# A change to a kernel

A Trainium2 kernel in raw Bass for eight cores. Each change is traced through the code before it is run; then its result is given, and at the end why.

## The inputs

From the reference program:

~~~python
kernel_name = 'mk_seq_postln_d1_jaxref_1024_2b0b7f'
~~~

The reference program's inputs, by name, type and shape, before any split over the cores:

~~~text
L0_attn_x: float32 [4, 4096, 1024]
L0_attn_W_in: float32 [1024, 3072]
L0_attn_b_in: float32 [3072]
L0_attn_k0: float32 [1, 1024, 128]
L0_attn_k1: float32 [1, 1024, 128]
L0_attn_gamma: float32 [1024]
L0_attn_beta: float32 [1024]
L0_attn_W_out: float32 [1024, 1024]
L0_attn_b_out: float32 [1024]
L0_ffn_norm1_w: float32 [1024]
L0_ffn_w1: float32 [4096, 1024]
L0_ffn_act_scale: float32 [1]
L0_ffn_act_bias: float32 [1]
L0_ffn_norm2_w: float32 [4096]
L0_ffn_w2: float32 [1024, 4096]
~~~

## The kernel

This version passes the check below. Parts that the changes do not touch are left out, as marked.

~~~python
import numpy as np
import ml_dtypes
import concourse.bass as bass
import concourse.mybir as mybir
# ... lines 5 to 12 stand in the diff
BFnp = ml_dtypes.bfloat16
D = 1024
OPROJ = 3072
HID = 4096
KS = 128
TILE = 128
NHALO = 2
NT = 16
NALL = NHALO + NT
NW1T = HID // TILE
NW2T = D // TILE
NWELEM = float(HID * D)
# ... lines 25 to 28 left out
def _phase_pair(phase_int, sgn):
    P = np.mod(phase_int, 256).astype(np.int64)
    S = np.asarray(sgn, np.float64).copy()
    quarter = (P % 64 == 0)
    v0 = np.select([P == 0, P == 64, P == 128, P == 192], [0.0, 1.0, 0.0, -1.0])
    S = np.where(quarter, S * v0, S)
    P = np.where(quarter, 64, P)
    return P.astype(np.float32), S.astype(np.float32)
def _host_consts():
# ... lines 38 to 41 left out
    def put(name, phase, sgn):
        P, S = _phase_pair(phase, np.broadcast_to(np.asarray(sgn, np.float64),
                                                  P0.shape))
        c["P_" + name] = P
        c["SGN_" + name] = S
# ... lines 47 to 92 left out
_DMA_LANES = {"DS": 12, "DQ": 6}
_SEMS = (("T", "V", "S", "Q")
         + tuple(f"DS{i}" for i in range(_DMA_LANES["DS"]))
         + tuple(f"DQ{i}" for i in range(_DMA_LANES["DQ"])))
_OWNER = {"T": "tensor", "V": "vector", "S": "scalar", "Q": "gpsimd"}
class Sch:
    def __init__(self):
        self.ops = {e: [] for e in _ENGS}
        self.cnt = {s: 0 for s in _SEMS}
        self.dma_rr = {"DS": 0, "DQ": 0}
    @staticmethod
    def _flat(deps):
        out = []
        def rec(d):
            if not d:
                return
            if isinstance(d, tuple) and len(d) == 2 and isinstance(d[0], str):
                out.append(d)
                return
            for x in d:
# ... lines 113 to 120 stand in the diff
                inc = {"tensor": "T", "vector": "V", "scalar": "S",
                       "gpsimd": "Q", "sync": None}[eng]
        tok = None
        if inc:
            if inc in _DMA_LANES:
                lane = self.dma_rr[inc]
                self.dma_rr[inc] = (lane + 1) % _DMA_LANES[inc]
                sem = f"{inc}{lane}"
                if self.cnt[sem] > 0:
                    deps = deps + ((sem, self.cnt[sem]),)
                self.cnt[sem] += 16
                tok = (sem, self.cnt[sem])
                self.ops[eng].append((fn, deps, sem))
                return tok
            self.cnt[inc] += 1
            tok = (inc, self.cnt[inc])
        self.ops[eng].append((fn, deps, inc))
        return tok
    def barrier(self):
        return tuple((s, v) for s, v in self.cnt.items() if v > 0)
    def replay(self, eng_name, e, sems):
# ... lines 142 to 148 stand in the diff
                    waited[s] = v
            inst = fn(e)
            if inc:
                assert inst is not None
                if inc.startswith("D"):
                    inst.then_inc(sems[inc], 16)
                else:
                    e.maybe_drain_then_inc((sems[inc], 1), fusable=True)
class Arena:
    def __init__(self, nc):
        self.nc = nc
        self.base = (nc.sbuf_base + 31) // 32 * 32
# ... lines 161 to 163 left out
    def alloc(self, name, shape, dtype):
# ... lines 165 to 167 left out
        assert self.cur <= self.total, \
# ... lines 169 to 171 left out
    def push(self):
        self.marks.append(self.cur)
    def pop(self):
        self.cur = self.marks.pop()
def build_nc():
# ... lines 177 to 181 left out
    x_own = din("x_own", [NT * TILE, D])
    x_halo = din("x_halo", [NHALO * TILE, D])
    hm = din("hm", [128, NHALO])
# ... lines 185 to 193 left out
    w1 = din("w1", [HID, D])
    as_i = din("as_i", [1, 1])
    ab_i = din("ab_i", [1, 1])
    nw2_r = din("nw2_r", [1, HID])
    w2 = din("w2", [D, HID])
    for cn, cs, _sd, cdd in _CONST_SPECS:
        din("c_" + cn, cs, cdd)
    out_d = nc.dram_tensor("out", [NT * TILE, D], F32, kind="ExternalOutput").ap()
    taps_d = {}
    for tname, _bk, tshape, tdt in _TAPS:
        taps_d[tname] = nc.dram_tensor(tname, tshape, tdt, kind="ExternalOutput").ap()
    sc_xp = nc.dram_tensor("sc_xp", [NT * TILE, D], BF16, kind="Internal").ap()
    sc_wq1 = nc.dram_tensor("sc_wq1", [HID, D], BF16, kind="Internal").ap()
    sc_wq2 = nc.dram_tensor("sc_wq2", [D, HID], BF16, kind="Internal").ap()
    ar = Arena(nc)
    A = ar.alloc
# ... lines 210 to 214 left out
    for tn in _TRIG_NAMES:
        cst[tn] = A("s_" + tn, [128, 128], _TRIG_SBUF_DT.get(tn, BF16))
    hm_s = A("hm_s", [128, NHALO], F32)
    epsc = A("epsc", [128, 2], F32)
    asab = A("asab", [128, 2], F32)
    mc1b = A("mc1b", [128, 1], F32)
    mc2b = A("mc2b", [128, 1], F32)
# ... lines 222 to 225 left out
    stat = {n: A("st_" + n, [128, 20], F32) for n in
            ("mu1", "m21", "rs1", "nmr1", "mu2", "m22", "rs2", "nmr2",
             "ssq", "amx1", "m1", "k1", "ss2", "amx2", "m2", "k2",
             "mu3", "m23", "rs3", "nmr3", "tmpa", "tmpb", "tmpc")}
    xp_t = [A(f"xp{i}", [128, D], BF16) for i in range(3)]
    out_t = A("outb", [128, D], F32)
# ... lines 232 to 254 left out
    ar.push()
    wqf = [A(f"wqf{i}", [128, HID], F32) for i in range(2)]
    wqb = [A(f"wqb{i}", [128, HID], BF16) for i in range(2)]
    wgt = A("wgt", [128, HID], BF16)
    totb = A("totb", [128, 1], F32)
    thrw = A("thrw", [128, 1], F32)
    nthrw = A("nthrw", [128, 1], F32)
    w_peak = ar.cur
    ar.pop()
    ar.push()
    wq1T = [A(f"wq1T{i}", [128, HID], BF16) for i in range(8)]
    wq2Tc = [A(f"wq2T{i}", [128, D], BF16) for i in range(32)]
# ... lines 267 to 282 stand in the diff
    psum_specs = [("ps_tr", [128, 1024], BF16), ("pj", [128, 1024], F32),
                  ("yc1", [128, 1024], F32), ("yc2", [128, 1024], F32),
                  ("ps_g", [128, 512], F32)]
    from contextlib import ExitStack
    ctx = ExitStack()
    ps = {n: ctx.enter_context(nc.psum_tensor(n, s, d)) for n, s, d in psum_specs}
    sems = {s: ctx.enter_context(nc.semaphore("sem_" + s)) for s in _SEMS}
    for _sn, _st in stat.items():
        sch.op("vector", (lambda st_: lambda e: e.memset(st_[:], 0.0))(_st), (), "V")
    tok_eps = sch.op("vector", lambda e: e.memset(epsc[:, 0:1], 1e-5), (), "V")
    tok_eps = sch.op("vector", lambda e: e.memset(epsc[:, 1:2], 1e-8), (tok_eps,), "V")
    free = {}
    tap_tok = {}
    def F(key):
        a, b = free.get(key), tap_tok.get(key)
        if b is None:
            return a
        return (a, b) if a is not None else b
    def pshalf(name, h):
        return ps[name][:, h * 512:(h + 1) * 512]
    def Fb(name):
        return (F(name + "0"), F(name + "1"))
    def setfree(name, tok):
        free[name + "0"] = tok
        free[name + "1"] = tok
    tok_cst = {}
    for cn, _s, csd, cdd in _CONST_SPECS:
        if cn.startswith("P_") or cn.startswith("SGN_"):
            continue
        if csd != cdd:
            tok_cst[cn] = sch.op("gpsimd", (lambda cn: lambda e: e.dma_start(
                out=cst[cn][:], in_=dram["c_" + cn]))(cn), (), "DQ")
        else:
            tok_cst[cn] = sch.op("sync", (lambda cn: lambda e: e.dma_start(
                out=cst[cn][:], in_=dram["c_" + cn]))(cn), (), "DS")
    _tp = 2.0 * np.pi
    _chi = float(np.float32(_tp / 256.0))
    _clo = float(np.float32(_tp / 256.0 - np.float64(_chi)))
    _thi = float(np.float32(_tp))
# ... lines 322 to 327 stand in the diff
        if _sin_set is None and ACT.Sin in fs:
            _sin_set = _i
# ... lines 330 to 336 stand in the diff
            ins=[], outs=[])))(_sin_set), (), None)
    stage = wf32[0]
    def _tslices(b):
        o = b * 640
        return (stage[:, o:o + 128], stage[:, o + 128:o + 256],
                stage[:, o + 256:o + 384], stage[:, o + 384:o + 512],
                stage[:, o + 512:o + 640])
    prev_gen = None
    prev_bank = [None, None]
    for ti, tn in enumerate(_TRIG_NAMES):
        b = ti % 2
        sP, sG, sA, sB, sC = _tslices(b)
        tokP = sch.op("sync", (lambda tn, sP: lambda e: e.dma_start(
            out=sP, in_=dram["c_P_" + tn]))(tn, sP), (prev_bank[b],), "DS")
        tokS = sch.op("sync", (lambda tn, sG: lambda e: e.dma_start(
            out=sG, in_=dram["c_SGN_" + tn]))(tn, sG), (prev_bank[b],), "DS")
        tg1 = sch.op("vector", (lambda sA, sP: lambda e: e.tensor_scalar(
            sA, sP, _chi, None, OP.mult))(sA, sP), (tokP,), "V")
        tg2 = sch.op("vector", (lambda sB, sP, sA: lambda e: e.scalar_tensor_tensor(
            sB, sP, _clo, sA, OP.mult, OP.add))(sB, sP, sA), (tg1,), "V")
        tg3 = sch.op("vector", (lambda sA, sP: lambda e: e.tensor_scalar(
            sA, sP, 128.5, None, OP.is_gt))(sA, sP), (tg2,), "V")
        tg4 = sch.op("vector", (lambda sC, sA, sB: lambda e: e.scalar_tensor_tensor(
            sC, sA, -_thi, sB, OP.mult, OP.add))(sC, sA, sB), (tg3,), "V")
        tg5 = sch.op("vector", (lambda sB, sA, sC: lambda e: e.scalar_tensor_tensor(
            sB, sA, -_tlo, sC, OP.mult, OP.add))(sB, sA, sC), (tg4,), "V")
        tg6 = sch.op("scalar", (lambda sC, sB: lambda e: e.activation(
            sC, sB, ACT.Sin))(sC, sB), (tg5,), "S")
        prev_gen = sch.op("vector", (lambda tn, sC, sG: lambda e: e.tensor_tensor(
            cst[tn][:], sC, sG, OP.mult))(tn, sC, sG), (tg6, tokS), "V")
        prev_bank[b] = prev_gen
        tok_cst[tn] = prev_gen
    sch.op("scalar", (lambda sid: lambda e: e.add_instruction(
        mybir.InstLoadActFuncSet(
            name=nc.get_next_instruction_name(), act_func_set_id=sid,
            ins=[], outs=[])))(_main_set), (prev_gen,), None)
    tok_hm = sch.op("sync", lambda e: e.dma_start(out=hm_s[:], in_=hm), (), "DS")
    tok_bin = sch.op("sync", lambda e: e.dma_start(
        out=thr_row[0:1, 0:1], in_=as_i), (), "DS")
    tok_abin = sch.op("sync", lambda e: e.dma_start(
        out=thr_row[0:1, 1:2], in_=ab_i), (), "DS")
    tok_ab_mm = sch.op("tensor", lambda e: e.matmul(
        ps["ps_g"][:, 0:2], cst["ones_row_f32"][:], thr_row[0:1, 0:2],
        start=True, stop=True), (tok_bin, tok_abin, tok_cst["ones_row_f32"]), "T")
    tok_asab = sch.op("vector", lambda e: e.tensor_copy(asab[:], ps["ps_g"][:, 0:2]),
                      (tok_ab_mm,), "V")
    free["ps_g"] = tok_asab
# ... lines 384 to 388 left out
    for ki, kd in ((0, k0_t), (1, k1_t)):
        tok_kload = sch.op("sync", (lambda kd: lambda e: e.dma_start(
            out=wf32[0][:, 0:8 * KS].rearrange("p (c k) -> p c k", c=8),
            in_=kd.rearrange("(c p) k -> p c k", p=128)))(kd),
            (F("wf32_0"),) if ki else (prev_gen,), "DS")
        tk_tr = None
        for c in range(8):
            tk_tr = sch.op("tensor", (lambda c: lambda e: e.transpose(
                ps["yc1"][:, c * 128:(c + 1) * 128], wf32[0][:, c * KS:(c + 1) * KS],
                cst["ident_f32"][:]))(c),
                (tok_kload, tok_cst["ident_f32"],
                 Fb("yc1") if c == 0 else None), "T")
        tok_kT = sch.op("vector", lambda e: e.tensor_copy(
            kT_b[:], ps["yc1"][:]), (tk_tr,), "V")
        setfree("yc1", tok_kT)
        free["wf32_0"] = tok_kT
        for tab, mat in (("C", "mc"), ("I", "mi"), ("B", "mb")):
            key = f"K{ki}{tab}"
            tmm = None
            for dc in range(2):
                tmm = sch.op("tensor", (lambda mat, dc: lambda e: e.matmul(
                    pshalf("pj", dc), cst[mat][:], kT_b[:, dc * 512:(dc + 1) * 512],
                    start=True, stop=True))(mat, dc),
                    (tok_kT, tok_cst[mat], F(f"pj{dc}")), "T" if dc == 1 else None)
            tev = sch.op("vector", (lambda key: lambda e: e.tensor_copy(
                Ktab[key][:], ps["pj"][:]))(key), (tmm,), "V")
            setfree("pj", tev)
        tok_k[ki] = tev
    bias_banks = [("pj", 0), ("pj", 1), ("yc1", 0), ("yc1", 1),
                  ("yc2", 0), ("yc2", 1)]
    gamma_s = stat["tmpa"]
    beta_s = stat["tmpb"]
    tok_gl = sch.op("sync", lambda e: e.dma_start(out=gamma_s[:, 0:8], in_=gamma_t), (), "DS")
    tok_bl = sch.op("sync", lambda e: e.dma_start(out=beta_s[:, 0:8], in_=beta_t), (), "DS")
# ... lines 423 to 425 left out
    for c in range(8):
        buf = c % 2
        tok_wdma = sch.op("sync", (lambda c, buf: lambda e: e.dma_start(
            out=wf32[buf][:], in_=W_in[c * 128:(c + 1) * 128, :]))(c, buf),
            prev_wdma[buf] + ((tok_k[1],) if c < 2 else ()), "DS")
# ... lines 431 to 433 left out
        for oc in range(6):
# ... lines 435 to 443 left out
    for oc in range(6):
# ... lines 445 to 459 left out
    def emit_ln_stats(j, srcbuf, pre, eps, deps):
        mu, m2m, rs_, nmr = (stat["mu" + pre], stat["m2" + pre],
# ... lines 462 to 464 left out
        tm2 = sch.op("scalar", (lambda: lambda e: e.activation(
            sq_sink[:, 0:srcbuf.shape[-1]] if False else sq_sink[:],
            srcbuf[:], ACT.Square, accum_out=m2m[:, j:j + 1]))(), deps, "S")
        tmua = sch.op("scalar", (lambda: lambda e: e.activation(
            mu[:, j:j + 1], mu[:, j:j + 1], ACT.Identity, scale=1.0 / D))(), (tmu,), "S")
        tm2a = sch.op("scalar", (lambda: lambda e: e.activation(
            m2m[:, j:j + 1], m2m[:, j:j + 1], ACT.Identity, scale=1.0 / D,
            bias=epsc[:, 0:1]))(), (tm2, tok_eps), "S")
        tmu2 = sch.op("scalar", (lambda: lambda e: e.activation(
            stat["tmpc"][:, j:j + 1], mu[:, j:j + 1], ACT.Square))(), (tmua,), "S")
        tvar = sch.op("vector", (lambda: lambda e: e.tensor_tensor(
            m2m[:, j:j + 1], m2m[:, j:j + 1], stat["tmpc"][:, j:j + 1], OP.subtract))(),
            (tm2a, tmu2), "V")
        trr = sch.op("scalar", (lambda: lambda e: e.activation(
            rs_[:, j:j + 1], m2m[:, j:j + 1], ACT.Ln))(), (tvar,), "S")
        trs = sch.op("scalar", (lambda: lambda e: e.activation(
            rs_[:, j:j + 1], rs_[:, j:j + 1], ACT.Exp, scale=-0.5))(), (trr,), "S")
        tnmr = sch.op("vector", (lambda: lambda e: e.scalar_tensor_tensor(
# ... lines 483 to 491 left out
    tok_xp_dma = [None] * NALL
    def tap(name, key_buf, deps, freekey=None):
        if not _TAPS:
            return
        for tname, bk, _s, _d in _TAPS:
            if bk == name:
                tk = sch.op("sync", (lambda tname, key_buf: lambda e: e.dma_start(
# ... lines 499 to 503 left out
    def emit_xload(j):
        xslot = j % 4
        src = x_halo[j * TILE:(j + 1) * TILE, :] if j < NHALO else \
# ... lines 507 to 509 left out
    def emit_ln1(j):
        xslot = j % 4
        trs, tnmr = emit_ln_stats(j, xr[xslot], "1", 1e-5, (tok_x[j],))
        xnb = j % 2
        tok_xn[j] = sch.op("scalar", (lambda j, xslot, xnb: lambda e: e.activation(
            xn[xnb][:], xr[xslot][:], ACT.Identity,
            bias=stat["nmr1"][:, j:j + 1], scale=stat["rs1"][:, j:j + 1]))(j, xslot, xnb),
# ... lines 517 to 519 left out
    def emit_front(j):
# ... lines 521 to 537 left out
        tmm = None
        for p in range(3):
            bankT = _PROJ_BANKS[p]
            for h in range(2):
                oc = 2 * p + h
                for c in range(8):
                    tmm = sch.op("tensor", (lambda oc, c, h, xnb, bankT: lambda e:
# ... lines 545 to 550 left out
                tmm = sch.op("tensor", (lambda oc, h, bankT: lambda e: e.matmul(
# ... lines 552 to 556 left out
            if j < NHALO and p == 0:
                tev = sch.op("vector", (lambda j, p, pslot, bankT: lambda e:
# ... lines 559 to 562 left out
            else:
                tev = sch.op("vector", (lambda p, pslot, bankT: lambda e:
# ... lines 565 to 571 left out
    def conv_hop(jj, src_bufs, src_toks, gate_buf, gate_off, gate_tok,
                 Kpre, dst_buf, dst_free_key, extra=()):
        tf1 = tf2 = None
        for dc in range(2):
# ... lines 576 to 585 left out
        for dc in range(2):
            tf2 = sch.op("tensor", (lambda dc: lambda e: e.matmul(
# ... lines 588 to 590 left out
            tf2 = sch.op("tensor", (lambda dc: lambda e: e.matmul(
# ... lines 592 to 596 left out
        for pi, (bank, tabk) in enumerate(
                (("yc1", Kpre + "C"), ("yc1", Kpre + "I"),
                 ("yc2", Kpre + "I"), ("yc2", Kpre + "B"))):
# ... lines 600 to 607 left out
        for dc in range(2):
# ... lines 609 to 631 left out
    def emit_conv2_wout(j):
# ... lines 633 to 651 left out
        tmm2 = None
        for oc in range(2):
            for c in range(8):
                tmm2 = sch.op("tensor", (lambda oc, c: lambda e: e.matmul(
# ... lines 656 to 661 left out
            tmm2 = sch.op("tensor", (lambda oc: lambda e: e.matmul(
# ... lines 663 to 676 left out
        xpb = j % 2
        tok_xp = sch.op("scalar", (lambda j, xpb: lambda e: e.activation(
            xp_t[xpb][:], r_buf[:], ACT.Identity,
            bias=stat["nmr2"][:, j:j + 1], scale=stat["rs2"][:, j:j + 1]))(j, xpb),
            (trs2, tnmr2, F(f"xp{xpb}")), "S")
        free["r_buf"] = tok_xp
        tok_xp_dma[j] = sch.op("gpsimd", (lambda j, xpb: lambda e: e.dma_start(
            out=sc_xp[(j - NHALO) * TILE:(j - NHALO + 1) * TILE, :],
            in_=xp_t[xpb][:]))(j, xpb), (tok_xp,), "DQ")
# ... lines 686 to 701 left out
    def wquant(wdram, ntiles, width, wsum, scdram, mc_t, wtcol):
        toks_sum = []
        prev = [F("wqf0"), F("wqf1")]
        for i in range(ntiles):
            buf = i % 2
            td = sch.op("gpsimd", (lambda i, buf: lambda e: e.dma_start(
                out=wqf[buf][:, 0:width], in_=wdram[i * 128:(i + 1) * 128, :]))(i, buf),
                barrierA + ((prev[buf],) if prev[buf] else ()), "DQ")
            ts_ = sch.op("vector", (lambda i, buf: lambda e: e.reduce_sum(
                wsum[:, i:i + 1], wqf[buf][:, 0:width], axis=AX,
                apply_absolute_value=True))(i, buf), (td,), "V")
            prev[buf] = ts_
            toks_sum.append(ts_)
        trow = sch.op("vector", (lambda: lambda e: e.reduce_sum(
            wtot[:, wtcol:wtcol + 1], wsum[:, 0:ntiles], axis=AX))(),
            tuple(toks_sum), "V")
        tap(f"wsum_{wtcol}", wsum, (trow,))
        tap(f"wtot_{wtcol}", wtot, (trow,), freekey="wtot")
        tmm = sch.op("tensor", (lambda: lambda e: e.matmul(
            ps["ps_g"][:, 0:1], cst["ones_sq_f32"][:], wtot[:, wtcol:wtcol + 1],
            start=True, stop=True))(), (trow, F("ps_g"), tok_cst["ones_sq_f32"]), "T")
        tev = sch.op("vector", (lambda: lambda e: e.tensor_copy(
            totb[:], ps["ps_g"][:, 0:1]))(), (tmm, F("totb")), "V")
        free["ps_g"] = tev
        tap(f"totb_{wtcol}", totb, (tev,), freekey="totb")
        tmc = sch.op("vector", (lambda: lambda e: e.tensor_scalar(
            mc_t[:], totb[:], 1.0 / NWELEM, 1e-5, OP.mult, OP.max))(), (tev,), "V")
        free["totb"] = tmc
        tth = sch.op("vector", (lambda: lambda e: e.tensor_scalar(
            thrw[:], mc_t[:], 0.5, None, OP.mult))(), (tmc, F("thrw")), "V")
        tnt = sch.op("vector", (lambda: lambda e: e.tensor_scalar(
            nthrw[:], thrw[:], -1.0, None, OP.mult))(), (tth, F("nthrw")), "V")
# ... lines 734 to 736 left out
        for i in range(ntiles):
            buf = i % 2
            td = sch.op("gpsimd", (lambda i, buf: lambda e: e.dma_start(
                out=wqf[buf][:, 0:width], in_=wdram[i * 128:(i + 1) * 128, :]))(i, buf),
                ((prev_d[buf],) if prev_d[buf] else (toks_sum[-1],)), "DQ")
            tg_ = sch.op("vector", (lambda i, buf: lambda e: e.tensor_scalar(
                wgt[:, 0:width], wqf[buf][:, 0:width], nthrw[:], None,
                OP.is_lt))(i, buf), (td, tnt, F("wgt")), "V")
            tq_ = sch.op("vector", (lambda i, buf: lambda e: e.scalar_tensor_tensor(
                wqb[buf][:, 0:width], wqf[buf][:, 0:width], thrw[:],
                wgt[:, 0:width], OP.is_gt, OP.subtract))(i, buf),
                (tg_, F(f"wqb{buf}")), "V")
            free["wgt"] = tq_
            prev_d[buf] = tq_
            tst = sch.op("sync", (lambda i, buf: lambda e: e.dma_start(
                out=scdram[i * 128:(i + 1) * 128, :], in_=wqb[buf][:, 0:width]))(i, buf),
                (tq_,), "DS")
            free[f"wqb{buf}"] = tst
            tlast = tst
            tstores.append(tst)
# ... lines 757 to 760 left out
        return tuple(tstores)
    tok_wq1 = wquant(w1, NW1T, D, wsum1, sc_wq1, mc1b, 0)
    tok_wq2 = wquant(w2, NW2T, HID, wsum2, sc_wq2, mc2b, 1)
    tap("mc1b", mc1b, tok_wq1)
    tap("mc2b", mc2b, tok_wq2)
    barrierW = sch.barrier()
    tok_wq1T = [None] * 8
    for dc in range(8):
        tok_wq1T[dc] = sch.op("sync", (lambda dc: lambda e: e.dma_start(
            out=wq1T[dc][:], in_=sc_wq1[:, dc * 128:(dc + 1) * 128],
            transpose=True))(dc), barrierW + tok_wq1, "DS")
    for dc in range(8):
        tap(f"wq1T{dc}", wq1T[dc], (tok_wq1T[dc],))
    tok_wq2T = [None] * 32
    for hc in range(32):
        tok_wq2T[hc] = sch.op("sync", (lambda hc: lambda e: e.dma_start(
            out=wq2Tc[hc][:], in_=sc_wq2[:, hc * 128:(hc + 1) * 128],
            transpose=True))(hc), barrierW + tok_wq2, "DS")
    tok_nw1row = sch.op("sync", lambda e: e.dma_start(
        out=t1[0:1, 0:D], in_=nw1_r), barrierW, "DS")
    tok_nw2row = sch.op("sync", lambda e: e.dma_start(
        out=t2f[0:1, 0:HID], in_=nw2_r), barrierW, "DS")
    tok_nwb = {}
    for oc in range(2):
        tm = sch.op("tensor", (lambda oc: lambda e: e.matmul(
            ps["ps_g"][:], cst["ones_row_f32"][:], t1[0:1, oc * 512:(oc + 1) * 512],
            start=True, stop=True))(oc), barrierW + (tok_nw1row, F("ps_g")), "T")
        tok_nwb[oc] = sch.op("vector", (lambda oc: lambda e: e.tensor_copy(
            nw1r[:, oc * 512:(oc + 1) * 512], ps["ps_g"][:]))(oc), (tm,), "V")
        free["ps_g"] = tok_nwb[oc]
    tok_nw1r = tok_nwb[1]
    tok_nw1r_T = tm
    for oc in range(8):
        tm = sch.op("tensor", (lambda oc: lambda e: e.matmul(
            ps["ps_g"][:], cst["ones_row_f32"][:], t2f[0:1, oc * 512:(oc + 1) * 512],
            start=True, stop=True))(oc), (tok_nw2row, F("ps_g")), "T")
        tok_nwb[oc] = sch.op("vector", (lambda oc: lambda e: e.tensor_copy(
            nw2r[:, oc * 512:(oc + 1) * 512], ps["ps_g"][:]))(oc), (tm,), "V")
        free["ps_g"] = tok_nwb[oc]
    tok_nw2r = tok_nwb[7]
# ... lines 801 to 1067 stand in the diff
        def _(e):
            sch.replay("sync", e, sems)
            for s, v in final:
                e.wait_ge(sems[s], v)
        @block.tensor
        def _(e):
            sch.replay("tensor", e, sems)
        @block.vector
        def _(e):
            sch.replay("vector", e, sems)
        @block.scalar
        def _(e):
# ... lines 1080 to 1086 left out
def kernel(L0_attn_x, L0_attn_W_in, L0_attn_b_in, L0_attn_k0, L0_attn_k1,
# ... lines 1088 to 1091 left out
    B, T, _ = x.shape
    consts = _host_consts()
    nc = build_nc()
    shared = {
# ... lines 1096 to 1109 left out
        "nw2_r": np.ascontiguousarray(np.asarray(L0_ffn_norm2_w, np.float32)).reshape(1, HID),
# ... lines 1111 to 1115 left out
    zeros_halo = np.zeros((NHALO * TILE, D), np.float32)
    hm0 = np.zeros((128, NHALO), np.float32)
    hm1 = np.ones((128, NHALO), np.float32)
    in_maps = []
    for core in range(8):
        b, h = core // 2, core % 2
        s = h * (NT * TILE)
        m = dict(shared)
        m["x_own"] = np.ascontiguousarray(x[b, s:s + NT * TILE])
# ... lines 1125 to 1127 left out
        else:
            m["x_halo"] = np.ascontiguousarray(x[b, s - NHALO * TILE:s])
            m["hm"] = hm1
        in_maps.append(m)
    res = run_bass_kernel_spmd(nc, in_maps, core_ids=list(range(8)))
    out = np.empty((B, T, D), res.results[0]["out"].dtype)
    for core in range(8):
        b, h = core // 2, core % 2
        s = h * (NT * TILE)
        out[b, s:s + NT * TILE] = res.results[core]["out"]
    return out
~~~

## The check

Each version is built for the chip and then run in the instruction-level simulator with its race detector on. The run must end, and the outputs must be finite and agree with the reference within bounds. A version can fail by a data race, a semaphore race, a deadlock, NaN or inf, wrong values, a read of memory that it has not written, or a refusal by the build. The simulator fills memory that was never written with NaN and refuses most reads of bytes that still belong to an earlier tile.

## Change 1, to the kernel above

~~~diff
--- before.py
+++ after.py
@@ -5,8 +5,7 @@
 from concourse.bass_utils import run_bass_kernel_spmd
 F32 = mybir.dt.float32
 BF16 = mybir.dt.bfloat16
-I32 = mybir.dt.int32
-U8 = mybir.dt.uint8
+F16 = mybir.dt.float16
 OP = mybir.AluOpType
 ACT = mybir.ActivationFunctionType
 AX = mybir.AxisListType.X
@@ -113,8 +112,8 @@
                 rec(x)
         rec(tuple(deps))
         return tuple(out)
-    def op(self, eng, fn, deps=(), inc=None):
-        deps = self._flat(deps)
+    def op(self, eng, fn, deps=(), inc=None, own=()):
+        deps = self._flat(deps) + tuple(("=" + s, v) for s, v in self._flat(own))
         if _LOCKSTEP:
             deps = self.barrier()
             if inc is None:
@@ -142,7 +141,9 @@
         waited = {}
         for fn, deps, inc in self.ops[eng_name]:
             for s, v in deps:
-                if _OWNER.get(s) == eng_name:
+                if s[0] == "=":
+                    s = s[1:]
+                elif _OWNER.get(s) == eng_name:
                     continue
                 if waited.get(s, 0) < v:
                     e.wait_ge(sems[s], v)
@@ -267,16 +268,17 @@
     nw1r = A("nw1r", [128, D], BF16)
     nw2r = A("nw2r", [128, HID], BF16)
     t1 = A("t1", [128, D], F32)
+    sqj = A("sqj", [128, 1024], BF16)
     xq1 = A("xq1", [128, D], BF16)
-    xq1T = A("xq1T", [128, D], BF16)
-    r1s = A("r1s", [128, 1024], F32)
+    xq1T = [A(f"xq1T{i}", [128, D], BF16) for i in range(2)]
+    r1s = [A(f"r1s{i}", [128, 1024], F32) for i in range(2)]
     t2f = A("t2f", [128, HID], F32)
-    it2s = [A(f"it2s{i}", [128, 1024], I32) for i in range(2)]
-    f2s = [A("f2s0", [128, 1024], BF16)]
-    g2s = [A("g2s0", [128, 1024], BF16)]
-    d2s = [A("d2s0", [128, 1024], BF16)]
-    xq2o = [A(f"xq2o{i}", [128, 1024], BF16) for i in range(3)]
-    xq2Tc = [A(f"xq2Tc{i}", [128, 1024], BF16) for i in range(2)]
+    q16 = [A(f"q16{i}", [128, 1024], F16) for i in range(2)]
+    xq2o = [A(f"xq2o{i}", [128, 1024], BF16) for i in range(2)]
+    xq2Tc = [A(f"xq2Tc{i}", [128, 1024], BF16) for i in range(3)]
+    bnst = A("bnst", [128, 12], F32)
+    mv3 = A("mv3", [128, 2 * NT], F32)
+    ch = A("ch", [128, 8 * 2 * NT], F32)
     b_peak = ar.cur
     ar.pop()
     sch = Sch()
@@ -322,6 +324,7 @@
     _tlo = float(np.float32(_tp - np.float64(_thi)))
     _sin_set = None
     _main_set = None
+    _sqrt_set = None
     from concourse.hw_specs import get_activation_tables
     for _i, _funcs in enumerate(get_activation_tables(nc.m.arch).values()):
         fs = set(_funcs)
@@ -330,7 +333,11 @@
         if _main_set is None and {ACT.Identity, ACT.Square, ACT.Relu,
                                   ACT.Ln, ACT.Exp}.issubset(fs):
             _main_set = _i
+        if _sqrt_set is None and {ACT.Identity, ACT.Square, ACT.Relu,
+                                  ACT.Sqrt}.issubset(fs):
+            _sqrt_set = _i
     assert _sin_set is not None and _main_set is not None
+    assert _sqrt_set is not None
     sch.op("scalar", (lambda sid: lambda e: e.add_instruction(
         mybir.InstLoadActFuncSet(
             name=nc.get_next_instruction_name(), act_func_set_id=sid,
@@ -801,267 +808,199 @@
     free["t1"] = tok_nw1r_T
     for _k in range(4):
         free[f"t2f{_k}"] = tm
-    def quant_round(dst_bf, src, m_col, itbuf, fbuf, gbuf, dbuf, width, deps,
-                    levels=1):
-        tcast = sch.op("scalar", (lambda: lambda e: e.activation(
-            itbuf[:, 0:width], src[:, 0:width], ACT.Identity, scale=m_col))(),
-            deps, "S")
-        tf = sch.op("vector", (lambda: lambda e: e.scalar_tensor_tensor(
-            fbuf[:, 0:width], src[:, 0:width], m_col, itbuf[:, 0:width],
-            OP.mult, OP.subtract))(), (tcast,), "V")
-        tabs = sch.op("scalar", (lambda: lambda e: e.activation(
-            dbuf[:, 0:width], fbuf[:, 0:width], ACT.Abs))(), (tf,), "S")
-        tsgn = sch.op("scalar", (lambda: lambda e: e.activation(
-            fbuf[:, 0:width], fbuf[:, 0:width], ACT.Sign))(), (tabs,), "S")
-        tn = sch.op("vector", (lambda: lambda e: e.tensor_scalar(
-            gbuf[:, 0:width], dbuf[:, 0:width], 0.5, None, OP.is_gt))(), (tabs,), "V")
-        for lv in range(1, levels):
-            tn = sch.op("vector", (lambda lv: lambda e: e.scalar_tensor_tensor(
-                gbuf[:, 0:width], dbuf[:, 0:width], 0.5 + lv, gbuf[:, 0:width],
-                OP.is_gt, OP.add))(lv), (tn,), "V")
-        td_ = sch.op("vector", (lambda: lambda e: e.tensor_tensor(
-            dbuf[:, 0:width], fbuf[:, 0:width], gbuf[:, 0:width], OP.mult))(),
-            (tn, tsgn), "V")
-        tq_ = sch.op("vector", (lambda: lambda e: e.tensor_tensor(
-            dst_bf[:, 0:width], itbuf[:, 0:width], dbuf[:, 0:width], OP.add))(),
-            (td_,), "V")
-        return tq_, tf
-    def rms_quant_chain(t, pre, ss_src_tok, amax_tok, mcb, nelem):
-        ssn, amx, mcol, kcol = (stat["ss" + pre] if ("ss" + pre) in stat else stat["ssq"],
-                                stat["amx" + pre], stat["m" + pre], stat["k" + pre])
-        ta = sch.op("scalar", (lambda: lambda e: e.activation(
-            stat["tmpa"][:, t:t + 1], ssn[:, t:t + 1], ACT.Identity,
-            scale=1.0 / nelem, bias=epsc[:, 1:2]))(), (ss_src_tok, tok_eps), "S")
-        tb = sch.op("scalar", (lambda: lambda e: e.activation(
-            stat["tmpb"][:, t:t + 1], stat["tmpa"][:, t:t + 1], ACT.Ln))(), (ta,), "S")
-        trs = sch.op("scalar", (lambda: lambda e: e.activation(
-            stat["tmpa"][:, t:t + 1], stat["tmpb"][:, t:t + 1], ACT.Exp,
-            scale=-0.5))(), (tb,), "S")
-        tc = sch.op("vector", (lambda: lambda e: e.tensor_tensor(
-            stat["tmpc"][:, t:t + 1], amx[:, t:t + 1], stat["tmpa"][:, t:t + 1],
-            OP.mult))(), (trs, amax_tok), "V")
-        tc2 = sch.op("vector", (lambda: lambda e: e.tensor_scalar(
-            stat["tmpc"][:, t:t + 1], stat["tmpc"][:, t:t + 1], 1e-5, None, OP.max))(),
-            (tc,), "V")
-        trc0 = sch.op("scalar", (lambda: lambda e: e.activation(
-            stat["tmpb"][:, t:t + 1], stat["tmpc"][:, t:t + 1], ACT.Ln))(), (tc2,), "S")
-        trc = sch.op("scalar", (lambda: lambda e: e.activation(
-            stat["tmpb"][:, t:t + 1], stat["tmpb"][:, t:t + 1], ACT.Exp,
-            scale=-1.0))(), (trc0,), "S")
-        tm_ = sch.op("vector", (lambda: lambda e: e.scalar_tensor_tensor(
-            mcol[:, t:t + 1], stat["tmpb"][:, t:t + 1], 127.0, stat["tmpa"][:, t:t + 1],
-            OP.mult, OP.mult))(), (trc, F("stm" + pre)), "V")
-        tk_ = sch.op("vector", (lambda: lambda e: e.scalar_tensor_tensor(
-            kcol[:, t:t + 1], stat["tmpc"][:, t:t + 1], 1.0 / 127.0, mcb,
-            OP.mult, OP.mult))(), (tc2, F("stk" + pre)), "V")
-        return tm_, tk_
+    sch.op("scalar", (lambda sid: lambda e: e.add_instruction(
+        mybir.InstLoadActFuncSet(
+            name=nc.get_next_instruction_name(), act_func_set_id=sid,
+            ins=[], outs=[])))(_sqrt_set), barrierW, None)
+    def ch_col(t, pre, i):
+        o = (t * 2 + pre) * 8 + i
+        return ch[:, o:o + 1]
+    def quantise(dst, src, m_col, q16b, m_tok, src_tok, q16_key, dst_key):
+        ta = sch.op("vector", lambda e: e.tensor_scalar(
+            q16b[:], src, m_col, 1536.0, OP.mult, OP.add),
+            (src_tok, F(q16_key)), "V", own=(m_tok,))
+        tb = sch.op("vector", lambda e: e.tensor_scalar(
+            dst[:], q16b[:], -1536.0, None, OP.add), (ta, F(dst_key)), "V")
+        free[q16_key] = tb
+        return ta, tb
+    def scale_chain(t, pre, ss_col, amax_col, n, mc_col, ss_tok, amax_tok):
+        std, rs, c, ic = (ch_col(t, pre, i) for i in range(4))
+        m, k = ch_col(t, pre, 4), ch_col(t, pre, 5)
+        t_std = sch.op("scalar", lambda e: e.activation(
+            std, ss_col, ACT.Sqrt, scale=1.0 / n, bias=epsc[:, 1:2]),
+            (ss_tok, tok_eps), "S", own=(ss_tok,))
+        t_rs = sch.op("vector", lambda e: e.reciprocal(rs, std), (t_std,), "V")
+        t_c = sch.op("vector", lambda e: e.tensor_scalar(
+            c, amax_col, rs, 1e-5, OP.mult, OP.max), (amax_tok,), "V", own=(t_rs, amax_tok))
+        t_ic = sch.op("vector", lambda e: e.reciprocal(ic, c), (), "V", own=(t_c,))
+        t_m = sch.op("vector", lambda e: e.tensor_scalar(
+            m, ic, rs, 127.0, OP.mult, OP.mult), (), "V", own=(t_ic,))
+        t_k = sch.op("vector", lambda e: e.tensor_scalar(
+            k, c, mc_col, 1.0 / 127.0, OP.mult, OP.mult), (), "V")
+        return m, k, t_m, t_k
     tok_out_dma = []
-    itp = [0]
-    Fst = {}
-    Sst = {}
-    def emit_stageF(t):
+    S1 = {}
+    S2 = {}
+    n16 = [0]
+    def emit_xp_load(t):
         xpb = t % 3
-        d = {"xpb": xpb}
-        tok_xpl = sch.op("sync", (lambda t, xpb: lambda e: e.dma_start(
-            out=xp_t[xpb][:], in_=sc_xp[t * TILE:(t + 1) * TILE, :]))(t, xpb),
-            (F(f"xp{xpb}"), tok_xp_dma[t + NHALO]), "DS")
-        tss = sch.op("scalar", (lambda t, xpb: lambda e: e.activation(
-            t1[:], xp_t[xpb][:], ACT.Square,
-            accum_out=stat["ssq"][:, t:t + 1]))(t, xpb),
-            (tok_xpl, F("t1")), "S")
-        tt1 = sch.op("vector", (lambda xpb: lambda e: e.tensor_tensor(
-            t1[:], xp_t[xpb][:], nw1r[:], OP.mult))(xpb),
-            (tss, tok_xpl, tok_nw1r), "V")
-        tam = sch.op("vector", (lambda t: lambda e: e.reduce_max(
-            stat["amx1"][:, t:t + 1], t1[:], axis=AX,
-            apply_absolute_value=True))(t), (tt1,), "V")
-        tm1, tk1 = rms_quant_chain(t, "1", tss, tam, mc1b[:], D)
-        d["tk1"] = tk1
-        tq1, _tf1 = quant_round(xq1, t1, stat["m1"][:, t:t + 1],
-                                it2s[itp[0]], xq1, g2s[0], d2s[0], 1024,
-                                (tm1, tt1, F("xq1"), F(f"it{itp[0]}")),
-                                levels=3)
-        free[f"it{itp[0]}"] = tq1
-        itp[0] ^= 1
-        free["t1"] = tq1
-        trq1 = []
-        for c in range(8):
-            trq1.append(sch.op("sync", (lambda c: lambda e: e.dma_start(
-                out=xq1T[:, c * 128:(c + 1) * 128],
-                in_=xq1[:, c * 128:(c + 1) * 128], transpose=True))(c),
-                (tq1, F("xq1T") if c == 0 else None), "DS"))
-        d["trq1"] = trq1
-        free["xq1"] = tuple(trq1)
-        return d
-    def emit_chunkSV(tp_, k):
-        tq2, tf2 = quant_round(
-            xq2o[k % 3], t2f[:, k * 1024:(k + 1) * 1024],
-            stat["m2"][:, tp_:tp_ + 1], it2s[itp[0]], f2s[0], g2s[0],
-            d2s[0], 1024,
-            (Sst[tp_]["tok_t2"][k], Sst[tp_]["tm2"], F(f"it{itp[0]}"),
-             F(f"xq2o{k % 3}")), levels=6)
-        free[f"it{itp[0]}"] = tq2
-        itp[0] ^= 1
-        free[f"t2f{k}"] = tf2
-        return tq2
-    def emit_superstrip(t, ss):
-        tmm = [None, None]
+        S1[t] = {"ld": sch.op("sync", lambda e: e.dma_start(
+            out=xp_t[xpb][:], in_=sc_xp[t * TILE:(t + 1) * TILE, :]),
+            (F(f"xp{xpb}"), tok_xp_dma[t + NHALO]) + (barrierW if t < 3 else ()), "DS")}
+    def emit_quant1(t):
+        xpb = t % 3
+        d = S1[t]
+        tss = sch.op("scalar", lambda e: e.activation(
+            sqj[:], xp_t[xpb][:], ACT.Square, accum_out=stat["ssq"][:, t:t + 1]),
+            (d["ld"],), "S")
+        tt1 = sch.op("vector", lambda e: e.tensor_tensor(
+            t1[:], xp_t[xpb][:], nw1r[:], OP.mult), (d["ld"], tok_nw1r, F("t1")), "V")
+        tam = sch.op("vector", lambda e: e.reduce_max(
+            stat["amx1"][:, t:t + 1], t1[:], axis=AX, apply_absolute_value=True), (tt1,), "V")
+        m, k, t_m, t_k = scale_chain(t, 0, stat["ssq"][:, t:t + 1], stat["amx1"][:, t:t + 1],
+                                     D, mc1b[:], tss, tam)
+        h = n16[0] % 2
+        n16[0] += 1
+        ta, tq = quantise(xq1, t1[:], m, q16[h], t_m, tt1, f"q16{h}", "xq1")
+        free["t1"] = ta
+        b = t % 2
+        d["xT"] = sch.op("sync", lambda e: e.dma_start(
+            out=xq1T[b][:].rearrange("p (j r) -> p j r", j=8), in_=xq1[:], transpose=True),
+            (tq, F(f"xq1T{b}")), "DS")
+        free["xq1"] = d["xT"]
+        d["k"], d["tk"] = k, t_k
+    def emit_up(t, c):
+        bank = ("pj", "yc2")[c % 2]
+        b = t % 2
+        tmm = None
         for h in range(2):
             for dc in range(8):
-                tmm[h] = sch.op("tensor",
-                    (lambda ss, dc, h: lambda e: e.matmul(
-                        pshalf("pj", h), xq1T[:, dc * 128:(dc + 1) * 128],
-                        wq1T[dc][:, ss * 1024 + h * 512:
-                                   ss * 1024 + (h + 1) * 512],
-                        start=(dc == 0), stop=(dc == 7)))(ss, dc, h),
-                    (Fst[t]["trq1"][dc],
-                     F(f"pj{h}") if dc == 0 else None,
+                tmm = sch.op("tensor", (lambda dc, h: lambda e: e.matmul(
+                    pshalf(bank, h), xq1T[b][:, dc * 128:(dc + 1) * 128],
+                    wq1T[dc][:, c * 1024 + h * 512:c * 1024 + (h + 1) * 512],
+                    start=(dc == 0), stop=(dc == 7)))(dc, h),
+                    (S1[t]["xT"], F(f"{bank}{h}") if dc == 0 else None,
                      tok_wq1T[dc] if t == 0 else None),
                     "T" if dc == 7 else None)
-        trel = sch.op("scalar", (lambda t: lambda e: e.activation(
-            r1s[:], ps["pj"][:], ACT.Relu,
-            scale=stat["k1"][:, t:t + 1]))(t),
-            (tmm[0], tmm[1], Fst[t]["tk1"], F("r1s")), "S")
-        setfree("pj", trel)
-        tsq = sch.op("scalar", (lambda: lambda e: e.activation(
-            r1s[:], r1s[:], ACT.Square))(), (trel,), "S")
-        th2 = sch.op("scalar", (lambda ss: lambda e: e.activation(
-            t2f[:, ss * 1024:(ss + 1) * 1024], r1s[:], ACT.Identity,
-            scale=asab[:, 0:1], bias=asab[:, 1:2]))(ss),
-            (tsq, tok_asab if t == 0 else None, F(f"t2f{ss}")), "S")
-        free["r1s"] = th2
-        if ss == 3:
-            free["xq1T"] = tmm[1]
-        return th2
-    def emit_chunkT(tp_, k, tq2):
-        kb = k % 2
-        ko = k % 3
-        trk = []
-        for c in range(8):
-            trk.append(sch.op("sync", (lambda c, kb, ko: lambda e: e.dma_start(
-                out=xq2Tc[kb][:, c * 128:(c + 1) * 128],
-                in_=xq2o[ko][:, c * 128:(c + 1) * 128],
-                transpose=True))(c, kb, ko),
-                (tq2, F(f"xq2Tc{kb}") if c == 0 else None), "DS"))
-        tmm2 = None
+        if c == 3:
+            free[f"xq1T{b}"] = tmm
+        rb = c % 2
+        trel = sch.op("scalar", lambda e: e.activation(
+            r1s[rb][:], ps[bank][:], ACT.Relu, scale=S1[t]["k"]),
+            (tmm, S1[t]["tk"]), "S")
+        setfree(bank, trel)
+        sch.op("scalar", lambda e: e.activation(r1s[rb][:], r1s[rb][:], ACT.Square), (), "S")
+        seg = t2f[:, c * 1024:(c + 1) * 1024]
+        ta = sch.op("scalar", lambda e: e.activation(
+            seg, r1s[rb][:], ACT.Identity, scale=asab[:, 0:1], bias=asab[:, 1:2]),
+            (tok_asab if t == 0 else None, F(f"t2f{c}")), "S")
+        tss = sch.op("scalar", lambda e: e.activation(
+            sqj[:], seg, ACT.Square, accum_out=stat["ss2"][:, 16 + c:17 + c]), (F("ss2"),), "S")
+        tt = sch.op("vector", lambda e: e.tensor_tensor(
+            seg, seg, nw2r[:, c * 1024:(c + 1) * 1024], OP.mult),
+            (tss, tok_nw2r if t == 0 else None), "V")
+        tam = sch.op("vector", lambda e: e.reduce_max(
+            stat["amx2"][:, 16 + c:17 + c], seg, axis=AX, apply_absolute_value=True), (tt,), "V")
+        S2.setdefault(t, {"ss": [], "t": [], "am": []})
+        S2[t]["ss"].append(tss)
+        S2[t]["t"].append(tt)
+        S2[t]["am"].append(tam)
+    def emit_quant2(t):
+        d = S2[t]
+        ss, am = stat["ss2"][:, t:t + 1], stat["amx2"][:, t:t + 1]
+        tssc = sch.op("vector", lambda e: e.reduce_sum(ss, stat["ss2"][:, 16:20], axis=AX),
+                      tuple(d["ss"]), "V")
+        free["ss2"] = tssc
+        tamc = sch.op("vector", lambda e: e.reduce_max(am, stat["amx2"][:, 16:20], axis=AX),
+                      (), "V", own=(d["am"][3],))
+        m, k, t_m, t_k = scale_chain(t, 1, ss, am, HID, mc2b[:], tssc, tamc)
+        d["k"], d["tk"], d["m"], d["tm"], d["xT"] = k, t_k, m, t_m, []
+    def emit_round2(t, chunks):
+        d = S2[t]
+        for c in chunks:
+            h = n16[0] % 2
+            n16[0] += 1
+            ta, tq = quantise(xq2o[c % 2], t2f[:, c * 1024:(c + 1) * 1024], d["m"], q16[h],
+                              d["tm"], d["t"][c], f"q16{h}", f"xq2o{c % 2}")
+            free[f"t2f{c}"] = ta
+            tx = sch.op("sync", (lambda c: lambda e: e.dma_start(
+                out=xq2Tc[c % 3][:].rearrange("p (j r) -> p j r", j=8), in_=xq2o[c % 2][:],
+                transpose=True))(c), (tq, F(f"xq2Tc{c % 3}")), "DS")
+            free[f"xq2o{c % 2}"] = tx
+            d["xT"].append(tx)
+    def emit_down(t, c):
+        tmm = None
         for oc in range(2):
             for q in range(8):
-                tmm2 = sch.op("tensor",
-                    (lambda k, q, oc, kb: lambda e: e.matmul(
-                        pshalf("yc1", oc),
-                        xq2Tc[kb][:, q * 128:(q + 1) * 128],
-                        wq2Tc[k * 8 + q][:, oc * 512:(oc + 1) * 512],
-                        start=(k == 0 and q == 0),
-                        stop=(k == 3 and q == 7),
-                        skip_group_check=True))(k, q, oc, kb),
-                    (trk[q],
-                     tok_wq2T[k * 8 + q] if tp_ == 0 and oc == 0 else None,
-                     F(f"yc1{oc}") if (k == 0 and q == 0) else None),
+                tmm = sch.op("tensor", (lambda q, oc: lambda e: e.matmul(
+                    pshalf("yc1", oc), xq2Tc[c % 3][:, q * 128:(q + 1) * 128],
+                    wq2Tc[c * 8 + q][:, oc * 512:(oc + 1) * 512],
+                    start=(c == 0 and q == 0), stop=(c == 3 and q == 7),
+                    skip_group_check=True))(q, oc),
+                    (S2[t]["xT"][c],
+                     tok_wq2T[c * 8 + q] if t == 0 and oc == 0 else None,
+                     F(f"yc1{oc}") if (c == 0 and q == 0) else None),
                     "T" if (oc == 1 and q == 7) else None)
-        free[f"xq2Tc{kb}"] = tmm2
-        free[f"xq2o{ko}"] = tuple(trk)
-        return tmm2
-    def emit_stat_chunk(t, k, th2_tok):
-        tss2 = sch.op("scalar", (lambda k: lambda e: e.activation(
-            t1[:], t2f[:, k * 1024:(k + 1) * 1024], ACT.Square,
-            accum_out=stat["ss2"][:, 16 + k:17 + k]))(k),
-            (th2_tok, F("t1")), "S")
-        tt2 = sch.op("vector", (lambda k: lambda e: e.tensor_tensor(
-            t2f[:, k * 1024:(k + 1) * 1024],
-            t2f[:, k * 1024:(k + 1) * 1024],
-            nw2r[:, k * 1024:(k + 1) * 1024], OP.mult))(k),
-            (tss2, tok_nw2r if t == 0 else None), "V")
-        tam2 = sch.op("vector", (lambda k: lambda e: e.reduce_max(
-            stat["amx2"][:, 16 + k:17 + k],
-            t2f[:, k * 1024:(k + 1) * 1024], axis=AX,
-            apply_absolute_value=True))(k), (tt2,), "V")
-        return tss2, tt2, tam2
-    def emit_stats(t, tok_sc):
-        d = {}
-        tok_ss2 = [x[0] for x in tok_sc]
-        tok_t2 = [x[1] for x in tok_sc]
-        tok_am2 = [x[2] for x in tok_sc]
-        tssc = sch.op("vector", (lambda t: lambda e: e.reduce_sum(
-            stat["ss2"][:, t:t + 1], stat["ss2"][:, 16:20], axis=AX))(t),
-            tuple(tok_ss2), "V")
-        tamc = sch.op("vector", (lambda t: lambda e: e.reduce_max(
-            stat["amx2"][:, t:t + 1], stat["amx2"][:, 16:20], axis=AX))(t),
-            tuple(tok_am2), "V")
-        tm2, tk2 = rms_quant_chain(t, "2", tssc, tamc, mc2b[:], HID)
-        d["tm2"], d["tk2"] = tm2, tk2
-        d["tok_t2"] = tok_t2
-        return d
-    emit_taps = None
-    Fst[0] = None
-    for t in range(NT + 1):
-        if t == 0:
-            Fst[0] = emit_stageF(0)
-        tok_sc = [None] * 4
-        tq2s = {}
-        tmm2_last = None
-        for k in range(6):
-            if t >= 1 and k < 4:
-                tq2s[k] = emit_chunkSV(t - 1, k)
-            if t < NT and 1 <= k <= 4:
-                th2_tok = emit_superstrip(t, k - 1)
-                tok_sc[k - 1] = emit_stat_chunk(t, k - 1, th2_tok)
-            if t >= 1 and k >= 2:
-                tmm2_last = emit_chunkT(t - 1, k - 2, tq2s[k - 2])
+        free[f"xq2Tc{c % 3}"] = tmm
+        S2[t]["mm"] = tmm
+    def emit_sum(t):
+        xpb = t % 3
+        tev = sch.op("vector", lambda e: e.scalar_tensor_tensor(
+            out_t[:], ps["yc1"][:], S2[t]["k"], xp_t[xpb][:], OP.mult, OP.add),
+            (S2[t]["mm"], F("outb")), "V", own=(S2[t]["tk"],))
+        setfree("yc1", tev)
+        free[f"xp{xpb}"] = tev
+        for h in range(2):
+            tbn = sch.op("vector", (lambda h: lambda e: e.bn_stats(
+                bnst[:, h * 6:(h + 1) * 6], out_t[:, h * 512:(h + 1) * 512]))(h), (), "V")
+        mu, var = mv3[:, 2 * t:2 * t + 1], mv3[:, 2 * t + 1:2 * t + 2]
+        tag = sch.op("vector", lambda e: e.bn_aggr(mv3[:, 2 * t:2 * t + 2], bnst[:]),
+                     (), "V", own=(tbn,))
+        S2[t]["mv"] = (mu, var, tag)
+    def emit_norm(t):
+        mu, var, tag = S2[t]["mv"]
+        std, rs, nmr = (stat[n][:, t:t + 1] for n in ("m23", "rs3", "nmr3"))
+        tsd = sch.op("scalar", lambda e: e.activation(
+            std, var, ACT.Sqrt, bias=epsc[:, 0:1]), (tag, tok_eps), "S")
+        trs = sch.op("vector", lambda e: e.reciprocal(rs, std), (tsd,), "V")
+        tnm = sch.op("vector", lambda e: e.scalar_tensor_tensor(
+            nmr, mu, -1.0, rs, OP.mult, OP.mult), (), "V", own=(trs,))
+        tout = sch.op("scalar", lambda e: e.activation(
+            out_t[:], out_t[:], ACT.Identity, bias=nmr, scale=rs), (tnm,), "S")
+        tdma = sch.op("sync", lambda e: e.dma_start(
+            out=out_d[t * TILE:(t + 1) * TILE, :], in_=out_t[:]), (tout,), "DS")
+        free["outb"] = tdma
+        tok_out_dma.append(tdma)
+    emit_xp_load(0)
+    emit_quant1(0)
+    for s in range(NT + 2):
+        t, p, o = s, s - 1, s - 2
+        if 0 <= p < NT:
+            emit_quant2(p)
+            emit_round2(p, (0, 1, 2))
+        if 0 <= o < NT:
+            emit_sum(o)
+        if t + 1 < NT:
+            emit_xp_load(t + 1)
         if t < NT:
-            Sst[t] = emit_stats(t, tok_sc)
+            emit_up(t, 0)
+            emit_up(t, 1)
+        if 0 <= o < NT:
+            emit_norm(o)
+        if 0 <= p < NT:
+            emit_down(p, 0)
+            emit_round2(p, (3,))
         if t + 1 < NT:
-            Fst[t + 1] = emit_stageF(t + 1)
-        if t >= 1:
-            tp_ = t - 1
-            pxpb = tp_ % 3
-            ev3 = sch.op("vector", (lambda tp_, pxpb: lambda e:
-                e.scalar_tensor_tensor(out_t[:], ps["yc1"][:],
-                                       stat["k2"][:, tp_:tp_ + 1],
-                                       xp_t[pxpb][:], OP.mult, OP.add))(tp_, pxpb),
-                (tmm2_last, Sst[tp_]["tk2"], F("outb")), "V")
-            setfree("yc1", ev3)
-            free[f"xp{pxpb}"] = ev3
-        if t >= 1:
-            tp_ = t - 1
-            tmu3 = sch.op("vector", (lambda tp_: lambda e: e.reduce_sum(
-                stat["mu3"][:, tp_:tp_ + 1], out_t[:], axis=AX))(tp_), (ev3,), "V")
-            tm23 = sch.op("scalar", (lambda tp_: lambda e: e.activation(
-                t1[:], out_t[:], ACT.Square,
-                accum_out=stat["m23"][:, tp_:tp_ + 1]))(tp_),
-                (ev3, F("t1")), "S")
-            tmua = sch.op("scalar", (lambda tp_: lambda e: e.activation(
-                stat["mu3"][:, tp_:tp_ + 1], stat["mu3"][:, tp_:tp_ + 1],
-                ACT.Identity, scale=1.0 / D))(tp_), (tmu3,), "S")
-            tm2a = sch.op("scalar", (lambda tp_: lambda e: e.activation(
-                stat["m23"][:, tp_:tp_ + 1], stat["m23"][:, tp_:tp_ + 1],
-                ACT.Identity, scale=1.0 / D, bias=epsc[:, 0:1]))(tp_),
-                (tm23, tok_eps), "S")
-            tmu2 = sch.op("scalar", (lambda tp_: lambda e: e.activation(
-                stat["tmpc"][:, tp_:tp_ + 1], stat["mu3"][:, tp_:tp_ + 1],
-                ACT.Square))(tp_), (tmua,), "S")
-            tvar = sch.op("vector", (lambda tp_: lambda e: e.tensor_tensor(
-                stat["m23"][:, tp_:tp_ + 1], stat["m23"][:, tp_:tp_ + 1],
-                stat["tmpc"][:, tp_:tp_ + 1], OP.subtract))(tp_),
-                (tm2a, tmu2), "V")
-            trr = sch.op("scalar", (lambda tp_: lambda e: e.activation(
-                stat["rs3"][:, tp_:tp_ + 1], stat["m23"][:, tp_:tp_ + 1],
-                ACT.Ln))(tp_), (tvar,), "S")
-            trs3 = sch.op("scalar", (lambda tp_: lambda e: e.activation(
-                stat["rs3"][:, tp_:tp_ + 1], stat["rs3"][:, tp_:tp_ + 1],
-                ACT.Exp, scale=-0.5))(tp_), (trr,), "S")
-            tnmr3 = sch.op("vector", (lambda tp_: lambda e: e.scalar_tensor_tensor(
-                stat["nmr3"][:, tp_:tp_ + 1], stat["mu3"][:, tp_:tp_ + 1], -1.0,
-                stat["rs3"][:, tp_:tp_ + 1], OP.mult, OP.mult))(tp_),
-                (trs3, tmua), "V")
-            tout = sch.op("scalar", (lambda tp_: lambda e: e.activation(
-                out_t[:], out_t[:], ACT.Identity,
-                bias=stat["nmr3"][:, tp_:tp_ + 1],
-                scale=stat["rs3"][:, tp_:tp_ + 1]))(tp_), (trs3, tnmr3), "S")
-            tdma = sch.op("sync", (lambda tp_: lambda e: e.dma_start(
-                out=out_d[tp_ * TILE:(tp_ + 1) * TILE, :], in_=out_t[:]))(tp_),
-                (tout,), "DS")
-            free["outb"] = tdma
-            tok_out_dma.append(tdma)
+            emit_quant1(t + 1)
+        if t < NT:
+            emit_up(t, 2)
+        if 0 <= p < NT:
+            emit_down(p, 1)
+        if t < NT:
+            emit_up(t, 3)
+        if 0 <= p < NT:
+            emit_down(p, 2)
+            emit_down(p, 3)
     final = sch.barrier()
     with nc.Block() as block:
         @block.sync
~~~

### Trace

1. Hunks in order.
 - Imports: `I32` and `U8` go, `F16` comes.
 - `op` gains `own`, whose tokens are stored with a "=" prefix; `replay` strips the prefix and waits even on the engine's own semaphore.
 - Arena B: new `sqj`, two `xq1T`, two `r1s`, `q16`, two `xq2o`, three `xq2Tc`, `bnst`, `mv3`, `ch`; `it2s/f2s/g2s/d2s` go.
 - Activation tables: `_sqrt_set` is searched, asserted and loaded after `barrierW`.
 - The FFN body is rewritten as a three-stage pipeline over `s` in 0..17, using PSUM `pj`, `yc2` (up) and `yc1` (down), fp16 rounding, one transposing DMA per chunk, and `bn_stats`/`bn_aggr`.

2. Space in arena B, per partition. Added: `sqj` 2048, `xq1T` +2048, `r1s` +4096, `q16` 4096, `xq2Tc` +2048, `bnst` 48, `mv3` 128, `ch` 1024. Removed: `it2s` 8192, `f2s/g2s/d2s` 6144, one `xq2o` 2048. The sum is 15536 against 16384, so the region shrinks by 848 bytes before padding. No space fault.

3. `own` parsing. `_flat((t_rs, amax_tok))` meets a 2-tuple whose first item is a tuple, so it recurses and yields both tokens. `own=(m_tok,)` has length one and recurses as well. In `replay`, `s[0] == "="` gives the bare name, and `waited` is keyed by that name. A vector wait on V names an earlier vector instruction's count, so it can be met. The DMA path appends its lane dependency after these and is unchanged.

4. Could the new order deadlock? Every token is made by an earlier `sch.op`, and every engine replays in emission order. A wait therefore always points backwards in one global order, and no cycle can form. The sync queue blocks in order too, but its waits also point backwards.

5. Late binding of lambdas. Bodies are replayed after the functions return. In `emit_up`, `bank`, `b`, `rb`, `seg` are assigned once per call, and `dc, h` are bound. In `emit_round2` the transpose binds `c`, and `quantise` is a separate call. `emit_sum` binds `h`, `emit_down` binds `q, oc`. `scale_chain` has its own frame. None picks up a later value.

6. First writes into arena B over the W region. Scalar waits `barrierW` at the table load, before `sqj`. Vector's first B write, the `nw1r` copy, waits for a matmul that itself waits `barrierW`. `emit_xp_load` adds `barrierW` for t < 3. `t1` starts with `free["t1"] = tok_nw1r_T`, and `t2f{k}` with the last broadcast matmul. The row loads are thus read before being overwritten.

7. `xp_t` slots. At s=0 tile 1 is loaded, at s=1 tile 2. At s=2, `emit_sum(0)` sets `free["xp0"]`, then `emit_xp_load(3)` waits on it. At s=14 tile 15 takes slot 0 after `emit_sum(12)`. The scalar Square read is ordered before that sum through `tss`, `t_std`, `t_rs` and the vector chain.

8. `xq1` and `xq1T`. `tb` waits the transpose in `free["xq1"]`. The transpose for t=2 waits `free["xq1T0"]`, set by `emit_up(0, 3)`, emitted at s=0; `emit_quant1(2)` comes at s=1. `emit_up(t, c)` waits `S1[t]["xT"]` on the tensor queue.

9. Does a single transposing DMA give the old layout? `out=xq1T[b][:].rearrange("p (j r) -> p j r", j=8), in_=xq1[:], transpose=True` should put `xq1[r, j*128+p]` at `[p, j, r]`, which is block j at columns j*128, the layout `emit_up` reads. The dtype is 2-byte, the partition count 128 is a multiple of 16, the destination is SBUF and the issuer is SP, which meets the transpose constraints the Trainium skill gives for the DMA engine. All transposes come from SP, hence one stream. How the builder maps a 3-D output is not printed, so a residual risk stays open here without a failure shown.

10. PSUM. The specs take 1+2+2+2+1 = 8 banks. `emit_up` c=0 uses `pj`, c=1 `yc2`, c=2 `pj` after `setfree(bank, trel)`. Each half starts with `start=(dc == 0)` in its own bank. `yc1` opens at c=0, q=0 waiting `F("yc1{oc}")`; `emit_sum(p-1)` precedes `emit_down(p, 0)` in the same step. Interleaved up matmuls touch other banks, so their first-matmul clearing, which the Trainium skill's PSUM page confines to one bank and its quadrants, leaves `yc1` alone.

11. `t2f`, `ss2`, `amx2`. At s=1, `emit_quant2(0)` sums `ss2[16:20]` and sets `free["ss2"]`; `emit_up(1, 0)`'s Square accumulation waits for it. `round2(0, (0,1,2))` precedes `emit_up(1, 0..2)` and `round2(0, (3,))` precedes `emit_up(1, 3)`, so each chunk waits its reader through `F("t2f{c}")`. `amx2` stays on vector. `own=(d["am"][3],)` covers the fresh maximum.

12. `xq2o` and `xq2Tc`. Chunks 0, 1, 2 take `xq2o` 0, 1, 0; chunk 2's `tb` waits chunk 0's transpose. `xq2Tc` takes 0, 1, 2, then chunk 3 reuses slot 0 after `emit_down(p, 0)`. The next tile's chunk 0 waits `emit_down(p, 3)`. The `xT` list holds entries 0..2 when `emit_down(p, 0)` is traced and entry 3 before `emit_down(p, 3)`.

13. Rounding. `src*m` lies within about ±127, so adding 1536 gives 1409 to 1663, inside [1024, 2048), where fp16 spacing is 1. Writing fp16 rounds to an integer, and subtracting 1536 is exact in bf16. No fp16 overflow arises.

14. Scales. `std = sqrt(ss/n + 1e-8)`, `c = max(amax*rs, 1e-5)`, `m = 127*rs/c`, `k = c*mc/127` equal the removed Ln/Exp formulas. `ch` ends at (15*2+1)*8+5 = 253 of 256. `t_k` reads `c` without its own wait, but `t_ic` already waited for `t_c`. Other fresh pointer scalars are covered: `m` by `own=(m_tok,)`, `rs` by `own=(t_rs, ...)`, `k` in the sum by `own`.

15. Tables. Square, Identity, Relu and Sqrt are the scalar functions after the switch; no Ln or Exp is left. The Trainium skill says cheap functions fill every set and there is a sqrt set; whether Square is in it rests on the assert. The old main set stays loaded through phase A because scalar is in order.

16. Normalisation. `bn_stats` reads 512 columns twice into 6+6 of `bnst`; `bn_aggr` waits `own=(tbn,)`; columns reach 31 of `mv3`'s 32. It replaces E[x²]−mean². `bn_stats` follows the `out_t` write on vector with no wait. The Trainium skill warns that same-engine reads can be stale, so is this new? The removed code did `reduce_sum(out_t)` straight after the same write under the same check, and each op still passes through `maybe_drain_then_inc`. `tout` waits `tnm`, after both stat reads; the next sum waits the output DMA. The last trip, s=17, does `emit_sum(15)` and `emit_norm(15)`, so all 16 tiles are stored.

17. `I32` and `U8` have no use in the printed remainder; left-out lines cannot be judged.

18. Weighing: no ordering gap or formula error was found. The riskiest new access is the read of `xq1T`/`xq2Tc` filled by one 3-D transposing DMA; `S1[t]["xT"]` and `S2[t]["xT"][c]` close its ordering, and only the builder's acceptance of the form stays open. The forecast is a pass.

Verdict before the run: it passes the check (chance of passing: 73 in 100).

### Result

The version passed the check. It also gave the right result on a Trainium2 chip.

## Why change 1 passed

A near version failed with a data race:

~~~text
RaceCondition: Single-core race (core 0)
WRITE(xq2Tc0_192) without proper synchronization with prior op READ(xq2Tc0_192) which is PE instruction #2246, but this WRITE is only synchronized with PE instructions through #2213. The current op is SDMA packets on HWDGE queue of SP (qSPDynamicHW) engines 0,1,2,3,4,5,6,7,8,9,10,11,12,13,14,15 (#131 on engine 0).
Prior Instruction I-3642 :  PE Matmult out=[dt.float32@yc1_set:[[1024, 128], [1, 512]]] in=[dt.bfloat16@wq2T0_146_set:[[1024, 128], [1, 512]], dt.bfloat16@xq2Tc0_192_set:[[1024, 128], [1, 128]]] start_tensor_calc=True stop_tensor_calc=False tile_size=(128, 128) tile_position=(0, 0) 
[cut]
~~~

From that version to this one:

~~~diff
--- before.py
+++ after.py
@@ -915,10 +915,12 @@
                       (), "V", own=(d["am"][3],))
         m, k, t_m, t_k = scale_chain(t, 1, ss, am, HID, mc2b[:], tssc, tamc)
-        d["k"], d["tk"], d["xT"] = k, t_k, []
-        for c in range(4):
+        d["k"], d["tk"], d["m"], d["tm"], d["xT"] = k, t_k, m, t_m, []
+    def emit_round2(t, chunks):
+        d = S2[t]
+        for c in chunks:
             h = n16[0] % 2
             n16[0] += 1
-            ta, tq = quantise(xq2o[c % 2], t2f[:, c * 1024:(c + 1) * 1024], m, q16[h],
-                              t_m, d["t"][c], f"q16{h}", f"xq2o{c % 2}")
+            ta, tq = quantise(xq2o[c % 2], t2f[:, c * 1024:(c + 1) * 1024], d["m"], q16[h],
+                              d["tm"], d["t"][c], f"q16{h}", f"xq2o{c % 2}")
             free[f"t2f{c}"] = ta
             tx = sch.op("sync", (lambda c: lambda e: e.dma_start(
@@ -971,5 +973,4 @@
         tok_out_dma.append(tdma)
     emit_xp_load(0)
-    emit_xp_load(1)
     emit_quant1(0)
     for s in range(NT + 2):
@@ -977,6 +978,9 @@
         if 0 <= p < NT:
             emit_quant2(p)
+            emit_round2(p, (0, 1, 2))
         if 0 <= o < NT:
             emit_sum(o)
+        if t + 1 < NT:
+            emit_xp_load(t + 1)
         if t < NT:
             emit_up(t, 0)
@@ -984,8 +988,7 @@
         if 0 <= o < NT:
             emit_norm(o)
-        if t + 2 < NT:
-            emit_xp_load(t + 2)
         if 0 <= p < NT:
             emit_down(p, 0)
+            emit_round2(p, (3,))
         if t + 1 < NT:
             emit_quant1(t + 1)
~~~

The easiest place to break is the fourth transpose of each tile. `xq2Tc` has three slots, so chunk 3 lands on `xq2Tc[c % 3]`, slot 0, which chunk 0 filled. Its only guard is `F(f"xq2Tc{c % 3}")`, and `F` returns whatever token is in `free` when the call is traced. `emit_down(p, 0)` stores that token with `free[f"xq2Tc{c % 3}"] = tmm`. Because `emit_round2(p, (3,))` is called after it, chunk 3 waits for the current tile's chunk 0 matmuls.

The near version ran `for c in range(4)` inside `emit_quant2`, before `emit_down(p, 0)`. The lookup then found the token of an earlier tile, or none. The message fits: SP's DMA writes `xq2Tc0_192` without waiting for PE #2246, which reads it with `wq2T0_146` and `start_tensor_calc=True`, which is `c == 0 and q == 0`; the write is ordered only through #2213.

The near version had the same lookup fault in `emit_xp_load(t + 2)`: slot (s+2)%3 holds tile s-1, whose `emit_sum` comes one step later. Loading `t + 1` after `emit_sum(o)` closes it; the printed message does not show that race.

The deciding rule, that a guard looked up before its reader is traced cannot name that reader, comes from the code; the unordered pair comes from the message.

The trace in hindsight. The forecast was right. Step 12 decided it: chunk 3 reuses slot 0 "after `emit_down(p, 0)`", the order the near version lacked; step 7 closed the `xp_t` slots the same way. The recount agrees: 15536 against 16384 bytes, 8 PSUM banks, `ch` index 253, `mv3` column 31.

Step 9 left the 3-D transposing output as a guess; the pass and the right chip result settle it. Step 16 rested partly on the removed code's precedent and on the unprinted `maybe_drain_then_inc`; the chip result supports this use but proves no general ordering. Step 15 rested on the assert, and step 17 on left-out lines; the build's success settles both.

To carry over. When a schedule looks up buffer-free tokens while it is being traced, check for every slot reuse that the last reader is emitted before the new writer, above all where chunks outnumber slots, as with four chunks over three here.
